# Rotary cross-attention followed by a top-8 routed expert-bias mix

A Trainium2 kernel in raw Bass, and a series of changes to it. Each change is traced through the code, then its result is given.

The kernel gives each engine its own instruction block and orders the blocks with counted semaphores. Values and keys are projected first and, but for the first group's keys, staged through DRAM, while queries are built per head group from seven block products accumulated in `bank_a`, `bank_b` and `bank_c`, with operands split into high and low parts. For each of 8 groups and 8 batches, TensorE forms scores, VectorE masks them and takes the row maximum, ScalarE exponentiates, and TensorE transposes the probabilities, applies the values and adds the output projection, which VectorE accumulates into `resid`. During the last group the `ffn` functions trail by one to three batches: they normalise `resid`, compute 64 router logits, keep the top 8 and mix expert biases into the output. Banks and buffers are reused under waits on counts such as `exp_done`, `pt_lo`, `ot_lo`, `proj_free` and `f_logit`.

## The inputs

The reference program's inputs, by name, type and shape:

~~~text
x: float32 [8, 128, 512]
ctx_4096: float32 [8, 128, 512]
pos_BxS2: int32 [8, 128]
mask_BxSxS2_ik0: int32 [8, 128, 128]
L0_xattn_Wq: float32 [512, 4096]
L0_xattn_Wk: float32 [512, 1024]
L0_xattn_Wv: float32 [512, 1024]
L0_xattn_Wo: float32 [4096, 512]
L0_ffn_router_weight: float32 [64, 512]
L0_ffn_router_bias: float32 [64]
L0_ffn_expert_bias: float32 [64, 512]
~~~

## The kernel

This version passes the check below. Parts that the changes do not touch are left out, as marked.

~~~python
from contextlib import ExitStack
import numpy as np
import concourse.bass as bass
from concourse import mybir
F32 = mybir.dt.float32
F32R = mybir.dt.float32r
BF16 = mybir.dt.bfloat16
I32 = mybir.dt.int32
ALU = mybir.AluOpType
ACT = mybir.ActivationFunctionType
X_AXIS = mybir.AxisListType.X
B, S, E = 8, 128, 512
KV, GH, D = 8, 4, 128
NX, TOP = 64, 8
MAX_POS, THETA = 512, 10000.0
EPS = 1e-5
SCALE = float(D) ** -0.5
MASKED = -(2.0**100)
P = 128
W = 512
C = E // P
T = B * S
HALF = D // 2
HB = W // S
NH = T // W
KB = KV // GH
STEPS = KV * B
FIRST = 2
PAIR = 2
HALVES = 2
A11, A12, S2, S3, S1, S4, A22 = range(7)
B11, B21, T3, B22, T1, T2, T4 = range(7)
PIECES = 4
W0, W3, W1, W2 = range(PIECES)
U_V = 0
U_K = U_V + KB * B
KK = KV * NH
Q0 = KK + 7
TABLE_AFTER = 5, 7
X_AFTER = 8
WARM = 10
KEYS = [(g, half) for g in range(KV) for half in range(NH)]
RA, RB = 2, 4
B_O = KB * C
FF = 2
WK = 4
VS, KS = 6, 4
def xattn_ffn(nc, x, ctx, pos, mask, rope, wq, wk, wv, wo, router, router_bias, expert_bias, out):
    v_dram = nc.dram_tensor("v_dram", (KV * NH * P, HB * D), F32, kind="Internal").ap()
    k_dram = nc.dram_tensor("k_dram", (KV * P, T), F32, kind="Internal").ap()
    with ExitStack() as stack:
        kib = 1024
        base = -(-nc.sbuf_base // 32) * 32
        def at(name, cols, dt, offset, parts=P):
            return nc.alloc_sbuf_tensor_at(name, [parts] + cols, dt, offset=base + int(offset * kib))
        def bank(name):
            return stack.enter_context(nc.psum_tensor(name, [P, W], F32))
        def sem(name):
            return stack.enter_context(nc.semaphore(name))
# ... lines 60 to 146 left out
        score = [bank("score0"), bank("score1")]
        probT = bank("probT")
        attnT = bank("attnT")
        outp0, bank_c = bank("outp0"), bank("bank_c")
        early_banks = [bank_a, bank_b, outp0, bank_c]
        table_bank = [score[0], score[1], probT, attnT]
        mixes = [bank_b] * (B - 2) + [score[1], score[0]]
        x_bank = [probT, attnT]
        dma_a = [sem(f"dma_a{i}") for i in range(RA)]
        dma_b = [sem(f"dma_b{i}") for i in range(RB)]
        dma_x = [sem(f"dma_x{i}") for i in range(NH)]
        dma_ctx = [sem(f"dma_ctx{i}") for i in range(NH * C)]
        dma_pos = sem("dma_pos")
# ... lines 160 to 262 left out
        def early_bank(u):
            return early_banks[u % len(early_banks)]
        def out_bank(b, last):
            return bank_c if last and b % 2 else outp0
        block = stack.enter_context(nc.Block())
        def heads(tile):
            return tile.rearrange("p (h k) -> p h k", h=GH)
        def chunks(tile):
            return tile.rearrange("p (c k) -> p c k", c=C)
        def halves(tile):
            return tile.rearrange("p (c k) -> p c k", c=HALVES)
        @block.sync
        def _(sp):
            def load_wo(g, h):
                sp.wait_ge(b_lo, B_O - RB + h + 1 + g * GH)
                sp.dma_start(ring_b[:, h, :], wo[bass.ds(g * (GH * D) + h * D, D), :]).then_inc(dma_b[h % RB], 16)
# ... lines 279 to 291 left out
            def load_wv(i):
                half, c = i // C, i % C
                sp.dma_start(ring_b[:, i % RB, :], wv[c * P:(c + 1) * P, half * W:(half + 1) * W]).then_inc(dma_b[i % RB], 16)
            def load_ctx(half, c):
                cols = slice(half * W, (half + 1) * W)
                sp.dma_start(ctx_in[:, c, cols], ctx[c * P:(c + 1) * P, cols]).then_inc(dma_ctx[half * C + c], 16)
            def load_x(half):
                rows = slice(half * HB, (half + 1) * HB)
                sp.dma_start(resid[:, rows, :], x[rows].rearrange("b s e -> s b e")).then_inc(dma_x[half], 16)
            v_tiles = v_dram.rearrange("(g n p) (b d) -> n b p g d", g=KV, n=NH, d=D)
            def store_v(i):
                half, b = i // B, i % B
                sp.wait_ge(proj_free, U_V + i + 1)
                sp.dma_start(v_tiles[b // HB, b % HB, :, half * GH:(half + 1) * GH, :],
                             heads(v_stage[:, i % VS, :])).then_inc(dma_vout[i % VS], 16)
            def store_k(k):
                g, half = KEYS[k]
                i = k - NH
                sp.wait_ge(rope_done, k + 1)
                sp.dma_start(k_dram[g * P:(g + 1) * P, half * W:(half + 1) * W], k_stage[:, i % KS, :]).then_inc(dma_kout[i % KS], 16)
            def load_v(g, half):
                sp.dma_start(v_raw[:, half, :], v_dram[bass.ds(g * (NH * P) + half * P, P), :]).then_inc(dma_v[half], 16)
            def load_k(g, half):
                cols = slice(half * W, (half + 1) * W)
                sp.dma_start(kT[:, cols], k_dram[bass.ds(g * P, P), cols]).then_inc(dma_k[half], 16)
# ... lines 317 to 328 left out
            sp.dma_start(mask_in[:, :, :], mask).then_inc(dma_mask, 16)
            sp.dma_start(ebias[0:NX, :], expert_bias).then_inc(dma_ffn, 16)
            sp.dma_start(ebias[NX:2 * NX, :], expert_bias).then_inc(dma_ffn, 16)
            for i in range(KB * B):
                store_v(i)
                if i in (B + 2, B + 4):
                    load_wk(RA + (i - B) // 2 - 1)
            sp.dma_start(routerT[:, :, :], router).then_inc(dma_router, 16)
            sp.dma_start(rbias[:, :], router_bias.unsqueeze(0).broadcast_to([P, NX])).then_inc(dma_ffn, 16)
            for i in range(VS):
                sp.wait_ge(dma_vout[i], 16 * len(range(i, KB * B, VS)))
# ... lines 340 to 383 left out
        def _(pool):
# ... lines 385 to 389 left out
            def lo_b(dst, hi, slot, count):
                pool.wait_ge(b_hi, count)
                pool.tensor_tensor(dst, ring_b[:, slot, :], hi.bitcast(F32), ALU.subtract).then_inc(b_lo, 1)
            def sum_w(dst, a, b, op, p, g, after=0):
                if after:
                    pool.wait_ge(w_summed, 4 * p + after + g * (4 * PAIR))
                pool.tensor_tensor(w_sum[:, dst - S2, :], a, b, op).then_inc(w_summed, 1)
            def sums12(p, g):
                for i in range(RA):
                    pool.wait_ge(dma_a[i], 16 * (KV // RA + p + 1) + g * (16 * PAIR))
                if p:
                    pool.wait_ge(a_lo, PIECES * p + g * (PIECES * PAIR))
                sum_w(S1, ring_a[:, 1, 0:2 * P], ring_a[:, 1, 2 * P:], ALU.add, p, g)
                sum_w(S2, w_sum[:, S1 - S2, :], ring_a[:, 0, 0:2 * P], ALU.subtract, p, g, after=1)
            def sum3(p, g):
                sum_w(S3, ring_a[:, 0, 0:2 * P], ring_a[:, 1, 0:2 * P], ALU.subtract, p, g)
            def sum4(p, g):
                sum_w(S4, ring_a[:, 0, 2 * P:], w_sum[:, 0, :], ALU.subtract, p, g, after=2)
            def lo_w(piece, p, g):
                hi, lo = w_hi[p % PAIR], w_lo[p % PAIR]
                pool.wait_ge(a_hi, PIECES * p + piece + 1 + g * (PIECES * PAIR))
                if piece == W0:
                    dst, src, top = lo[:, A11:A12 + 1], chunks(ring_a[:, 0, :]), hi[:, A11:A12 + 1]
# ... lines 413 to 418 left out
                if piece != W3:
                    dst, top = dst.rearrange("p a c k -> p (a c k)"), top.rearrange("p a c k -> p (a c k)")
                    src = src.rearrange("p a k -> p (a k)")
                pool.tensor_tensor(dst, src, top.bitcast(F32), ALU.subtract).then_inc(a_lo, 1)
            pool.memset(ident[:, :], 0.0).then_inc(ident_done, 1)
            pool.memset(power[:, :], -0.5).then_inc(power_done, 1)
            pool.wait_ge(ident_done, 1)
# ... lines 426 to 444 left out
            def sum_x(k):
# ... lines 446 to 448 left out
                if i == 0:
                    pool.wait_ge(x_copied, B)
                    pool.tensor_tensor(x_raw[:, T1, c, :], x_raw[:, T3, c, :], x_raw[:, B11, c, :], ALU.subtract).then_inc(x_summed, 1)
                elif i == 1:
                    pool.tensor_tensor(x_raw[:, T3, c, :], x_raw[:, B22, c, :], x_raw[:, T3, c, :], ALU.subtract).then_inc(x_summed, 1)
                elif i == 2:
                    pool.tensor_tensor(x_raw[:, T2, c, :], x_raw[:, B22, c, :], x_raw[:, T1, c, :], ALU.subtract).then_inc(x_summed, 1)
                else:
                    pool.tensor_tensor(x_raw[:, T4, c, :], x_raw[:, B21, c, :], x_raw[:, T2, c, :], ALU.subtract).then_inc(x_summed, 1)
            for k, (g, half) in enumerate(KEYS):
                if g == 0:
# ... lines 460 to 487 left out
            def lo_wo(g, h):
                lo_b(wo_lo[:, h, :], wo_hi[:, h, :], h, B_O + h + 1 + g * GH)
# ... lines 490 to 517 left out
            ROPE_HALF = (0, 1, 0, 0, 0, 1, 1, 1)
            def step(g, b, lead=True, last=False):
                n = b + g * B
                if last and b == 0:
                    rotate((Q0, g, B), 1)
                if b not in (0, 4) and not last:
                    rotate((Q0 + b, g, B), ROPE_HALF[b])
                if b in (0, 1):
                    lo_wo(g, 2 * b)
                    lo_wo(g, 2 * b + 1)
                if lead and not last:
                    p = (4 if b < 5 else 5)
                    if b in (2, 5):
                        sums12(p, g)
                        lo_w(W0, p, g)
                    if b in (3, 6):
                        sum3(p, g)
                        sum4(p, g)
                        lo_w(W3, p, g)
                    if b in (4, 7):
                        lo_w(W1, p, g)
                        lo_w(W2, p, g)
                if b == 3:
                    lo_v(g, 1)
                if b == 6 and not last:
                    lo_v(g + 1, 0)
                if b in (0, 4) and not last:
                    rotate((Q0 + b, g, B), ROPE_HALF[b])
                if last and b == 0:
                    pool.wait_ge(f_ebhi, 1)
                    pool.tensor_tensor(ff_eb_lo[:, :], ebias[:, :], ff_eb_hi[:, :].bitcast(F32), ALU.subtract).then_inc(f_eblo, 1)
                if last:
                    ffn(b)
                if not (last and b + FIRST >= B):
                    soften(b % 2, n + FIRST + 1)
            def ffn(b):
                if b >= 3:
                    ffn_weight(b - 3)
                if 1 <= b < B + 1:
                    ffn_rstd(b - 1)
# ... lines 558 to 591 left out
        def _(act):
# ... lines 593 to 641 left out
            def hi_b(dst, slot):
                act.activation(dst, ring_b[:, slot, :], ACT.Copy).then_inc(b_hi, 1)
# ... lines 644 to 749 left out
            def step(g, b, first=False, lead=True, last=False):
# ... lines 751 to 777 left out
                if last and b == 0:
                    act.wait_ge(dma_ffn, 48)
                    act.activation(ff_eb_hi[:, :], ebias[:, :], ACT.Copy).then_inc(f_ebhi, 1)
                if last and b == 2:
                    act.wait_ge(f_colsum, 1)
                    act.activation(ff_colsum[:, :], bank_b[:, 0:NX], ACT.Copy, scale=-1.0).then_inc(f_colsums, 1)
                if last:
                    ffn(b, 0)
# ... lines 786 to 804 left out
                if not (first and b == 0):
                    act.wait_ge(o_done, n * GH)
                act.activation(oT_hi[:, :], attnT[:, :], ACT.Copy).then_inc(ot_hi, 1)
                if b == 0:
                    for h in range(GH):
# ... lines 810 to 812 left out
                if last:
                    ffn(b, 1)
            def ffn(b, part):
                if part == 0 and b >= 3:
                    ffn_kept(b - 3)
                if part == 0 and b >= 2:
                    ffn_xT(b - 2)
                if part == 0 and b >= 3:
                    ffn_scale(b - 3)
                if part == 1 and b >= 2:
                    ffn_exp(b - 2)
            def ffn_xT(b):
                act.wait_ge(f_xT, b + 1)
                if b >= 1:
                    act.wait_ge(f_raw, b)
                act.activation(ff_xT[:, :], bank_a[:, :], ACT.Copy).then_inc(f_xTs, 1)
            def ffn_scale(b):
                act.wait_ge(f_scale, b + 1)
                act.wait_ge(f_bias, b + 1)
                if b >= FF:
                    act.wait_ge(f_out, b - FF + 1)
                act.activation(ff_y[:, b % FF, :], resid[:, b, :], ACT.Identity,
                               bias=ff_bias[:, b % 2:b % 2 + 1], scale=ff_scale[:, b % 2:b % 2 + 1]).then_inc(f_y, 1)
            def ffn_exp(b):
                act.wait_ge(f_max, b + 1)
                if b >= FF:
                    act.wait_ge(f_kept, b - FF + 1)
                    act.wait_ge(f_rsum, b - FF + 1)
                act.activation(ff_exp[:, b % FF, :], ff_logit[:, :], ACT.Exp, bias=ff_negmax[:, :],
                               accum_out=ff_sum[:, b % FF:b % FF + 1]).then_inc(f_exp, 1)
            def ffn_kept(b):
                act.wait_ge(f_keptT, b + 1)
                if b >= 1:
                    act.wait_ge(f_mix, b)
                act.activation(ff_splitT[:, :], mixes[b][:, 0:S], ACT.Copy).then_inc(f_keptTs, 1)
            for b in range(B):
                step(0, b, first=True)
            with act.Fori(1, KV - 2) as g:
                for b in range(B):
                    step(g, b)
            for b in range(B):
                step(KV - 2, b, lead=False)
            for b in range(B):
                step(KV - 1, b, last=True)
            ffn(B, 0)
            ffn(B, 1)
            ffn_xT(B - 1)
            ffn_kept(B - 2)
            ffn_scale(B - 2)
            ffn_exp(B - 1)
            ffn_kept(B - 1)
            ffn_scale(B - 1)
        @block.vector
        def _(dve):
            def times_cos(src, k, g, per, dst, half):
                dve.wait_ge(rot_done, k + 1 + g * per)
                dve.tensor_tensor(dst, src, cosT[:, half * W:(half + 1) * W], ALU.mult).then_inc(proj_free, 1)
            def add_rotated(k, g, per, src, dst):
                dve.wait_ge(sin_done, k + 1 + g * per)
                dve.wait_ge(proj_free, U_K + k + 1 + g * per)
                dve.tensor_tensor(dst, src, rot[:, k % 2, :], ALU.add).then_inc(rope_done, 1)
            dve.memset(rot[:, 0, :], 0.0).then_inc(warm_done, 1)
            dve.wait_ge(dma_pos, 16)
# ... lines 876 to 892 left out
            def copy_values(i):
                dve.wait_ge(proj_done, U_V + i + 1)
                if i >= VS:
                    dve.wait_ge(dma_vout[i % VS], 16 * (i // VS))
                dve.tensor_copy(v_stage[:, i % VS, :], early_bank(U_V + i)[:, :]).then_inc(proj_free, 1)
            def normalise_x(b):
                if b >= 2:
# ... lines 900 to 902 left out
            for i in range(KB * B):
                copy_values(i)
                if i in (3, 5):
                    half = 0 if i == 3 else 1
                    dve.wait_ge(dma_x[half], 16)
                    for b in range(half * HB, (half + 1) * HB):
                        dve.bn_stats(x_stats[:, b, :], resid[:, b, :]).then_inc(x_counted, 1)
                if i == 5:
                    dve.wait_ge(x_counted, B)
                    for b in range(B):
                        dve.bn_aggr(x_mv[:, b, :], x_stats[:, b, :]).then_inc(x_averaged, 1)
                    dve.wait_ge(x_averaged, B)
                    dve.tensor_scalar(x_var[:, :], x_mv[:, :, 1], EPS, None, ALU.add).then_inc(var_done, 1)
                if i == X_AFTER - 2:
                    dve.wait_ge(rstd_done, 1)
# ... lines 918 to 924 left out
            def lo_x(i, count):
                dve.wait_ge(x_summed, 8)
                dve.wait_ge(xhi_done, count)
                dve.tensor_tensor(x_lo[:, i, :, :].rearrange("p c k -> p (c k)"), x_raw[:, i, :, :].rearrange("p c k -> p (c k)"),
                                  x_hi[:, i, :, :].rearrange("p c k -> p (c k)").bitcast(F32), ALU.subtract).then_inc(xlo_done, 1)
            for k, (g, half) in enumerate(KEYS):
                i = k - NH
# ... lines 932 to 949 left out
            def rope_query(src, head, k, g, half, part):
                dst = qT[:, half, head, :]
                if part == 0:
                    times_cos(src, k, g, B, dst, half)
                else:
                    add_rotated(k, g, B, dst, dst)
            def make_c11(p, g, ropes=0):
                if ropes:
                    dve.wait_ge(proj_free, U_K + ropes + g * B)
                dve.wait_ge(m2_done, p + 1 + g * PAIR)
                dve.wait_ge(s_done, p + 1 + g * PAIR)
                dve.tensor_tensor(hold[:, 3 * (p % PAIR), :], bank_b[:, :], part_s[:, :], ALU.add).then_inc(c11_done, 1)
            def make_c22(p, g, ropes=0):
                if ropes:
                    dve.wait_ge(proj_free, U_K + ropes + g * B)
                dve.wait_ge(m5_done, p + 1 + g * PAIR)
                dve.wait_ge(u_done, p + 1 + g * PAIR)
                dve.tensor_tensor(hold[:, 1 + 2 * (p % PAIR), :], bank_c[:, :], part_u[:, :], ALU.add).then_inc(c22_done, 1)
            def make_c12(p, g, ropes=0):
                if ropes:
                    dve.wait_ge(proj_free, U_K + ropes + g * B)
                dve.wait_ge(m3_done, p + 1 + g * PAIR)
                dve.wait_ge(t_done, p + 1 + g * PAIR)
                dve.tensor_tensor(hold[:, 2 + 2 * (p % PAIR), :], bank_c[:, :], part_t[:, :], ALU.add).then_inc(c12_done, 1)
            def mask_scores(p, b, count):
                dve.wait_ge(qk_done, count)
                dve.scalar_tensor_tensor(heads(score[p][:, :]), heads(score[p][:, :]), SCALE,
                                         mask_bias[:, b, :].unsqueeze(1).broadcast_to([P, GH, S]),
                                         ALU.mult, ALU.add).then_inc(masked, 1)
            def row_max(p, count, first=False):
                dve.wait_ge(masked, count)
                if not first:
                    dve.wait_ge(exp_done, count - 2)
                dve.tensor_reduce(negmax[:, p, :], heads(score[p][:, :]), X_AXIS, ALU.max, negate=True).then_inc(max_done, 1)
            def invert_sums(p, count, first=False):
                dve.wait_ge(exp_done, count)
                if not first:
                    dve.wait_ge(soft_done, count - 2)
                dve.reciprocal(rsum[:, p, :], sums[:, p, :]).then_inc(rsum_done, 1)
            def accumulate(b, count, first, last):
                dve.wait_ge(o_done, count * GH)
                if not first:
                    dve.wait_ge(acc_done, count - B)
                dve.tensor_tensor(resid[:, b, :], resid[:, b, :], out_bank(b, last)[:, :], ALU.add).then_inc(acc_done, 1)
            def lo_p(n, first=False):
                dve.wait_ge(pt_hi, n + 1)
                if not first:
                    dve.wait_ge(pv_done, n)
                dve.tensor_tensor(pT_lo[:, :], probT[:, :], pT_hi[:, :].bitcast(F32), ALU.subtract).then_inc(pt_lo, 1)
            def lo_o(n, first=False):
                dve.wait_ge(ot_hi, n + 1)
                if not first:
                    dve.wait_ge(o_done, n * GH)
                dve.tensor_tensor(oT_lo[:, :], attnT[:, :], oT_hi[:, :].bitcast(F32), ALU.subtract).then_inc(ot_lo, 1)
            for i in range(KS):
                dve.wait_ge(dma_kout[i], 16 * len(range(i, KK - NH, KS)))
# ... lines 1006 to 1009 left out
            rope_query(bank_a[:, :], 2, KK + 1, 0, 0, 0)
            make_c12(0, 0)
            rope_query(None, 2, KK + 1, 0, 0, 1)
            make_c11(1, 0)
            rope_query(hold[:, 3, :], 1, KK + 2, 0, 0, 0)
            rope_query(None, 1, KK + 2, 0, 0, 1)
            make_c22(1, 0, KK + 3)
            rope_query(bank_a[:, :], 3, KK + 3, 0, 0, 0)
            make_c12(1, 0)
            rope_query(None, 3, KK + 3, 0, 0, 1)
            make_c11(2, 0, KK + 1)
            mask_scores(0, 0, 1)
            row_max(0, 1, True)
            rope_query(hold[:, 1, :], 2, KK + 4, 0, 1, 0)
            mask_scores(1, 1, 2)
            row_max(1, 2, True)
            rope_query(None, 2, KK + 4, 0, 1, 1)
# ... lines 1027 to 1032 left out
            ROPES = {1: (4, 1, 1), 2: (0, 0, 0), 3: (3, 1, 0), 5: (1, 2, 1), 6: (2, 0, 1), 7: (3, 3, 1)}
            def step(g, b, first=False, lead=True, last=False):
                n = b + g * B
                ahead = not (last and b + FIRST >= B)
                if not last:
                    if b == 0:
                        make_c22(2, g, Q0 - 2)
                    if b == 1:
                        make_c12(2, g, Q0 - 1)
                    if b == 2:
                        dve.wait_ge(rope_done, Q0 + 1 + g * B)
                        make_c11(3, g)
                    if b == 4:
                        make_c22(3, g, Q0 + 4)
                    if b == 5:
                        make_c12(3, g, Q0 + 2)
                    if b == 6 and lead:
                        make_c11(4, g, Q0 + 3)
                if ahead:
                    mask_scores(b % 2, (b + FIRST) % B, n + FIRST + 1)
                if last and b == 0:
                    rope_query(hold[:, 4, :], 1, Q0, g, 1, 0)
                if not last:
                    if b == 1:
                        add_rotated(Q0, g, B, hold[:, 3, :], qT[:, 0, 2, :])
                    if b == 5:
                        add_rotated(Q0 + 4, g, B, qT[:, 0, 3, :], qT[:, 0, 3, :])
                    if b in ROPES:
                        slot, head, half = ROPES[b]
                        rope_query(hold[:, slot, :], head, Q0 + b, g, half, 0)
                if last:
                    ffn(b, 0)
                lo_p(n, first and b == 0)
                if ahead:
                    row_max(b % 2, n + FIRST + 1)
                if last and b == 0:
                    rope_query(None, 1, Q0, g, 1, 1)
                if not last and b in ROPES:
                    rope_query(None, head, Q0 + b, g, half, 1)
                if not (first and b == 0):
                    accumulate((b - 1) % B, n, first, last and b > 0)
                if last:
                    ffn(b, 1)
                if ahead:
                    invert_sums(b % 2, n + FIRST + 1)
                if not last:
                    if b == 0:
                        dve.wait_ge(proj_free, U_K + Q0 + g * B)
                        times_cos(bank_a[:, :], Q0, g, B, hold[:, 3, :], 0)
                    if b == 4:
                        times_cos(bank_a[:, :], Q0 + 4, g, B, qT[:, 0, 3, :], 0)
                lo_o(n, first and b == 0)
                if last:
                    ffn(b, 2)
            def ffn(b, part):
                if part == 0 and b >= 3:
                    ffn_keep(b - 3)
                if part == 1 and b >= 1:
                    ffn_stats(b - 1)
                if part == 2 and b >= 2:
                    ffn_max(b - 2)
                if part == 2 and b >= 3:
                    ffn_out(b - 3)
            def ffn_stats(b):
                dve.wait_ge(acc_done, B * (KV - 1) + b + 1)
                dve.bn_stats(ff_stats[:, :], resid[:, b, :]).then_inc(f_stats, 1)
                dve.wait_ge(f_stats, b + 1)
                if b >= 1:
                    dve.wait_ge(f_mr, b)
                dve.bn_aggr(ff_mv[:, :], ff_stats[:, :]).then_inc(f_mv, 1)
                dve.wait_ge(f_mv, b + 1)
                if b >= 1:
                    dve.wait_ge(f_rstd, b)
                dve.tensor_scalar(ff_var[:, :], ff_mv[:, 1:2], EPS, None, ALU.add).then_inc(f_var, 1)
            def ffn_max(b):
                dve.wait_ge(f_mr, b + 1)
                if b == 0:
                    dve.wait_ge(f_colsums, 1)
                    dve.wait_ge(dma_ffn, 48)
                dve.scalar_tensor_tensor(ff_shift[:, b % 2, :], ff_colsum[:, :], ff_mr[:, b % 2:b % 2 + 1], rbias[:, :],
                                         ALU.mult, ALU.add).then_inc(f_shift, 1)
                dve.wait_ge(f_shift, b + 1)
                dve.wait_ge(f_rstd, b + 1)
                dve.wait_ge(f_raw, b + 1)
                if b >= 1:
                    dve.wait_ge(f_exp, b)
                dve.scalar_tensor_tensor(ff_logit[:, :], bank_a[:, 0:NX], ff_rstd[:, b % 2:b % 2 + 1], ff_shift[:, b % 2, :],
                                         ALU.mult, ALU.add).then_inc(f_logit, 1)
                dve.wait_ge(f_logit, b + 1)
                dve.tensor_reduce(ff_negmax[:, :], ff_logit[:, :], X_AXIS, ALU.max, negate=True).then_inc(f_max, 1)
            def ffn_keep(b):
                exp, rest = ff_exp[:, b % FF, :], ff_rest[:, b % FF, :]
                dve.wait_ge(f_exp, b + 1)
                dve.max(ff_top[:, :], exp).then_inc(f_top, 1)
                dve.wait_ge(f_top, b + 1)
                dve.match_replace(rest, ff_top[:, :], exp, 0.0).then_inc(f_rest, 1)
                if b >= 2:
                    dve.wait_ge(f_out, b - 1)
                dve.reciprocal(ff_rsum[:, b % FF:b % FF + 1], ff_sum[:, b % FF:b % FF + 1]).then_inc(f_rsum, 1)
                dve.wait_ge(f_rest, b + 1)
                dve.tensor_tensor(ff_kept[:, :], exp, rest, ALU.subtract).then_inc(f_kept, 1)
                if b >= 1:
                    dve.wait_ge(f_weight, b)
                dve.tensor_reduce(ff_kept_sum[:, :], ff_top[:, :], X_AXIS, ALU.add).then_inc(f_ksum, 1)
                dve.wait_ge(f_kept, b + 1)
                if b >= 1:
                    dve.wait_ge(f_keptT, b)
                dve.tensor_copy(ff_split[:, 0, :], ff_kept[:, :]).then_inc(f_khi, 1)
                dve.wait_ge(f_khi, b + 1)
                dve.tensor_tensor(ff_split[:, 1, :], ff_kept[:, :], ff_split[:, 0, :].bitcast(F32), ALU.subtract).then_inc(f_klo, 1)
            def ffn_out(b):
                dve.wait_ge(f_y, b + 1)
                if b >= 2:
                    dve.wait_ge(dma_out[b % 2], 16 * (b // 2))
                dve.wait_ge(f_mix, b + 1)
                dve.scalar_tensor_tensor(ff_out[:, b % 2, :], mixes[b][:, :], ff_rsum[:, b % FF:b % FF + 1], ff_y[:, b % FF, :],
                                         ALU.mult, ALU.add).then_inc(f_out, 1)
# ... lines 1150 to 1152 left out
                for b in range(B):
                    step(g, b)
            for b in range(B):
                step(KV - 2, b, lead=False)
            for b in range(B):
                step(KV - 1, b, last=True)
            ffn(B, 0)
            accumulate(B - 1, STEPS, False, True)
            ffn(B, 1)
            ffn_max(B - 2)
            ffn_keep(B - 2)
            ffn_out(B - 3)
            ffn_max(B - 1)
            ffn_keep(B - 1)
            ffn_out(B - 2)
            ffn_out(B - 1)
        @block.tensor
        def _(pe):
            def pair(ps, operands, start, stop):
                s_hi, s_lo, m_hi, m_lo = operands
                pe.matmul(ps, s_hi, m_hi, start=start, stop=False)
                pe.matmul(ps, s_hi, m_lo, start=False, stop=False)
                return pe.matmul(ps, s_lo, m_hi, start=False, stop=stop)
            def three(ps, pairs):
                for i, operands in enumerate(pairs):
                    last = pair(ps, operands, i == 0, i == len(pairs) - 1)
                return last
            def product(ps, r, i, j, start, stop):
                for c in range(HALVES):
                    w, m = (w_hi[r][:, i, c, :], w_lo[r][:, i, c, :]), (x_hi[:, j, c, :], x_lo[:, j, c, :])
                    pe.matmul(ps[:, :], w[0], m[0], start=start and c == 0, stop=False, skip_group_check=True)
                    pe.matmul(ps[:, :], w[0], m[1], start=False, stop=False, skip_group_check=True)
                    last = pe.matmul(ps[:, :], w[1], m[0], start=False, stop=stop and c == HALVES - 1, skip_group_check=True)
                return last
            def wait_piece(piece, p, g):
                pe.wait_ge(a_lo, PIECES * p + piece + 1 + g * (PIECES * PAIR))
            def m1(p, g, free):
                wait_piece(W0, p, g)
                pe.wait_ge(proj_free, free + g * B)
                product(bank_a, p % PAIR, A11, B11, True, False).then_inc(m1_done, 1)
            def m2(p, g):
                wait_piece(W0, p, g)
                if p:
                    pe.wait_ge(c11_done, p + g * PAIR)
                product(bank_b, p % PAIR, A12, B21, True, True).then_inc(m2_done, 1)
            def m6(p, g):
                wait_piece(W1, p, g)
                pe.wait_ge(s_done, p + 1 + g * PAIR)
                product(bank_a, p % PAIR, S2, T2, False, False).then_inc(m6_done, 1)
            def m7(p, g):
                wait_piece(W1, p, g)
                pe.wait_ge(t_done, p + 1 + g * PAIR)
                product(bank_a, p % PAIR, S3, T3, False, False).then_inc(m7_done, 1)
            def m5(p, g):
                wait_piece(W2, p, g)
                if p:
                    pe.wait_ge(c12_done, p + g * PAIR)
                product(bank_c, p % PAIR, S1, T1, True, False).then_inc(m5_done, 1)
            def m4(p, g):
                wait_piece(W3, p, g)
                pe.wait_ge(u_done, p + 1 + g * PAIR)
                product(bank_a, p % PAIR, A22, T4, False, True).then_inc(m4_done, 1)
            def m3(p, g):
                wait_piece(W2, p, g)
                pe.wait_ge(c22_done, p + 1 + g * PAIR)
                product(bank_c, p % PAIR, S4, B22, False, True).then_inc(m3_done, 1)
            def transpose_table(half):
                for b in range(half * HB, (half + 1) * HB):
                    pe.wait_ge(dma_table[b], 16)
                for kind in range(2):
                    i = 2 * half + kind
                    for b in range(HB):
                        last = pe.transpose(table_bank[i][:, b * S:(b + 1) * S], table[:, half * HB + b, kind * D:(kind + 1) * D],
                                            ident[:, :])
                    last.then_inc(table_ps, 1)
# ... lines 1228 to 1256 left out
            for i in range(len(early_banks), KB * B):
# ... lines 1258 to 1261 left out
                if i == HB:
                    pe.wait_ge(ctx_lo, 2 * C)
                pe.wait_ge(proj_free, u - len(early_banks) + 1)
                rows = slice(b * S, (b + 1) * S)
                three(early_bank(u)[:, :], [(ctxT_hi[:, c, rows], ctxT_lo[:, c, rows],
# ... lines 1267 to 1273 left out
            for k, (g, half) in enumerate(KEYS):
                u = U_K + k
                if half == 0:
                    pe.wait_ge(k_lo, g + 1)
                pe.wait_ge(proj_free, u - len(early_banks) + 1)
                cols = slice(half * W, (half + 1) * W)
                three(early_bank(u)[:, :], [(wk_hi[:, g % WK, c, :], wk_lo[:, g % WK, c, :],
                                             ctxT_hi[:, c, cols], ctxT_lo[:, c, cols]) for c in range(C)]).then_inc(proj_done, 1)
            def scores(b0, g, first=False, last=False):
                p, b = b0 % 2, b0 % B
                half, group = b // HB, b0 // B
                pe.wait_ge(rope_done, KK + (half + 1) * GH + (half if not last else 0) + group * B + g * B)
                if not first:
                    pe.wait_ge(exp_done, b0 - 1 + g * B)
                if not (isinstance(g, int) and g + group == 0):
                    pe.wait_ge(dma_k[half], group * 16 + g * 16)
                for h in range(GH):
                    last = pe.matmul(score[p][:, h * S:(h + 1) * S], qT[:, half, h, b % HB * S:(b % HB + 1) * S],
                                     kT[:, b * S:(b + 1) * S], start=True, stop=True)
                last.then_inc(qk_done, 1)
            def output(b, n, first, fresh, g, last, before_last=None):
                ps = out_bank(b, last)
                pe.wait_ge(ot_lo, n + 1)
                if not first:
                    pe.wait_ge(acc_done, n - 1 if last and b else n)
                for h in range(GH):
                    if fresh:
                        pe.wait_ge(b_lo, B_O + h + 1 + g * GH)
                    cols = slice(h * S, (h + 1) * S)
                    w = (wo_hi[:, h, :], wo_lo[:, h, :])
                    if before_last and h == GH - 1:
                        before_last()
                    pe.matmul(ps[:, :], oT_hi[:, cols], w[0], start=h == 0, stop=False)
                    pe.matmul(ps[:, :], oT_hi[:, cols], w[1], start=False, stop=False)
                    pe.matmul(ps[:, :], oT_lo[:, cols], w[0], start=False, stop=h == GH - 1).then_inc(o_done, 1)
            def step(g, b, first=False, lead=True, last=False):
                n = b + g * B
                if not (last and b + FIRST >= B):
                    scores(b + FIRST, g, last=last)
                pe.wait_ge(soft_done, n + 1)
                if not (first and b == 0):
                    pe.wait_ge(pt_lo, n)
                for h in range(GH):
                    ins = pe.transpose(probT[:, h * S:(h + 1) * S], probs[:, b % 2, h, :], ident[:, :])
                ins.then_inc(pt_done, 1)
                if not last:
                    if b == 0:
                        m4(2, g)
                    if b == 1:
                        m1(3, g, U_K + Q0 + 1)
                    if b == 2:
                        m6(3, g)
                    if b == 3:
                        m7(3, g)
                    if b == 4:
                        m4(3, g)
                    if lead:
                        if b == 5:
                            m1(4, g, U_K + Q0 + 5)
                        if b == 6:
                            m6(4, g)
                        if b == 7:
                            m7(4, g)
                if not (first and b == 0):
                    output((b - 1) % B, n - 1, first and b == 1, b == 1, g, last and b > 0, (lambda: ffn(b, 0)) if last else None)
                pe.wait_ge(pt_lo, n + 1)
                if b % HB == 0:
                    pe.wait_ge(vlo_done, b // HB + 1 + g * NH)
                if not (first and b == 0):
                    pe.wait_ge(ot_lo, n)
                cols = slice(b % HB * D, (b % HB + 1) * D)
                three(attnT[:, :], [(v_hi[:, b // HB, cols], v_lo[:, b // HB, cols], pT_hi[:, :], pT_lo[:, :])]).then_inc(pv_done, 1)
                if not last:
                    if b == 0:
                        m3(2, g)
                    if b == 1:
                        m2(3, g)
                    if b == 3:
                        m5(3, g)
                    if b == 4:
                        m3(3, g)
                    if lead:
                        if b == 5:
                            m2(4, g)
                        if b == 7:
                            m5(4, g)
                if last and b == 1:
                    ffn_colsum()
                if last:
                    ffn(b, 1)
            def ffn(b, part):
                if part == 0 and b >= 2:
                    ffn_xT(b - 2)
                if part == 0 and b >= 3:
                    ffn_kept(b - 3)
                if part == 1 and b >= 2:
                    ffn_logits(b - 2)
                if part == 1 and b >= 3:
                    ffn_mix(b - 3)
# ... lines 1373 to 1377 left out
                    last = pe.matmul(bank_b[:, 0:NX], ones[:, :], routerT[:, c, :], start=c == 0, stop=c == C - 1)
                last.then_inc(f_colsum, 1)
            def ffn_xT(b):
                pe.wait_ge(acc_done, B * (KV - 1) + b + 1)
                if b == 0:
                    pe.wait_ge(proj_free, U_K + Q0 + 5 + (KV - 2) * B)
                else:
                    pe.wait_ge(f_logit, b)
                for c in range(C):
                    last = pe.transpose(bank_a[:, c * P:(c + 1) * P], resid[:, b, c * P:(c + 1) * P], ident[:, :])
                last.then_inc(f_xT, 1)
            def ffn_logits(b):
                pe.wait_ge(f_xTs, b + 1)
                for c in range(C):
                    last = pe.matmul(bank_a[:, 0:NX], ff_xT[:, c * P:(c + 1) * P], routerT[:, c, :], start=c == 0, stop=c == C - 1)
                last.then_inc(f_raw, 1)
            def ffn_kept(b):
                pe.wait_ge(f_klo, b + 1)
                if b == 0:
                    pe.wait_ge(f_colsums, 1)
                elif b < B - 2:
                    pe.wait_ge(f_out, b)
                else:
                    pe.wait_ge(exp_done, STEPS)
                pe.transpose(mixes[b][:, 0:S], ff_split[:, :, :].rearrange("p a k -> p (a k)").bitcast(F32), ident[:, :]).then_inc(f_keptT, 1)
            def ffn_mix(b):
                pe.wait_ge(f_keptTs, b + 1)
                if b == 0:
                    pe.wait_ge(f_ebhi, 1)
                    pe.wait_ge(f_eblo, 1)
                pe.matmul(mixes[b][:, :], ff_splitT[:, :], ff_eb_hi[:, :], start=True, stop=False)
                pe.matmul(mixes[b][:, :], ff_splitT[:, :], ff_eb_lo[:, :], start=False, stop=True).then_inc(f_mix, 1)
            pe.wait_ge(xlo_done, 7)
            m1(0, 0, U_K + KK - 3)
            pe.wait_ge(proj_free, U_K + KK - 2)
            m2(0, 0)
            m6(0, 0)
            pe.wait_ge(proj_free, U_K + KK)
            m5(0, 0)
            m7(0, 0)
# ... lines 1418 to 1436 left out
                for b in range(B):
                    step(g, b)
            for b in range(B):
                step(KV - 2, b, lead=False)
            for b in range(B):
                step(KV - 1, b, last=True)
            output(B - 1, STEPS - 1, False, False, KV - 1, True, lambda: ffn(B, 0))
            ffn(B, 1)
            ffn_xT(B - 1)
            ffn_kept(B - 2)
            ffn_logits(B - 1)
            ffn_mix(B - 2)
            ffn_kept(B - 1)
            ffn_mix(B - 1)
def rope_table():
    inv = (np.float32(1.0) / np.float32(THETA) ** (np.arange(0, D, 2, dtype=np.float32) / np.float32(D))).astype(np.float32)
    angle = np.arange(MAX_POS, dtype=np.float32)[:, None] * inv[None, :]
    cos, sin = np.cos(angle), np.sin(angle)
    return np.concatenate([cos, cos, -sin, sin], axis=1).astype(np.float32)
def kernel(x, ctx_4096, pos_BxS2, mask_BxSxS2_ik0, L0_xattn_Wq, L0_xattn_Wk, L0_xattn_Wv, L0_xattn_Wo,
# ... lines 1457 to 1459 left out
    def tiled(w, n):
        return w.reshape(C, P, n, D).transpose(2, 1, 0, 3).reshape(n, P, C * D)
# ... lines 1462 to 1477 left out
    ins = [nc.dram_tensor(k, a.shape, mybir.dt.from_np(a.dtype), kind="ExternalInput").ap() for k, a in arrays.items()]
    out = nc.dram_tensor("out", (B, S, E), F32, kind="ExternalOutput").ap()
# ... lines 1480 to 1482 left out
~~~

## The check

Each version is built for the chip and then run in the instruction-level simulator with its race detector on. The run must end, and the outputs must be finite and agree with the reference within bounds. A version can fail by a data race (a PSUM bank conflict among them), a semaphore race, a deadlock, NaN or inf, wrong values, a read of memory that it has not written, or a refusal by the build. The simulator fills memory that was never written with NaN and refuses most reads of bytes that still belong to an earlier tile.

## Change 1, to the kernel above

~~~diff
--- before.py
+++ after.py
@@ -150,7 +150,8 @@
         outp0, bank_c = bank("outp0"), bank("bank_c")
         early_banks = [bank_a, bank_b, outp0, bank_c]
         table_bank = [score[0], score[1], probT, attnT]
-        mixes = [bank_b] * (B - 2) + [score[1], score[0]]
+        mixes = [bank_b] * (B - 2) + [score[1], attnT]
+        logit_bank = [bank_a] * (B - 2) + [score[0], probT]
         x_bank = [probT, attnT]
         dma_a = [sem(f"dma_a{i}") for i in range(RA)]
         dma_b = [sem(f"dma_b{i}") for i in range(RB)]
@@ -825,7 +826,7 @@
                 act.wait_ge(f_xT, b + 1)
                 if b >= 1:
                     act.wait_ge(f_raw, b)
-                act.activation(ff_xT[:, :], bank_a[:, :], ACT.Copy).then_inc(f_xTs, 1)
+                act.activation(ff_xT[:, :], logit_bank[b][:, :], ACT.Copy).then_inc(f_xTs, 1)
             def ffn_scale(b):
                 act.wait_ge(f_scale, b + 1)
                 act.wait_ge(f_bias, b + 1)
@@ -854,12 +855,14 @@
                 step(KV - 2, b, lead=False)
             for b in range(B):
                 step(KV - 1, b, last=True)
-            ffn(B, 0)
-            ffn(B, 1)
+            ffn_xT(B - 2)
+            ffn_kept(B - 3)
+            ffn_exp(B - 2)
+            ffn_scale(B - 3)
             ffn_xT(B - 1)
             ffn_kept(B - 2)
+            ffn_exp(B - 1)
             ffn_scale(B - 2)
-            ffn_exp(B - 1)
             ffn_kept(B - 1)
             ffn_scale(B - 1)
         @block.vector
@@ -1116,7 +1119,7 @@
                 dve.wait_ge(f_raw, b + 1)
                 if b >= 1:
                     dve.wait_ge(f_exp, b)
-                dve.scalar_tensor_tensor(ff_logit[:, :], bank_a[:, 0:NX], ff_rstd[:, b % 2:b % 2 + 1], ff_shift[:, b % 2, :],
+                dve.scalar_tensor_tensor(ff_logit[:, :], logit_bank[b][:, 0:NX], ff_rstd[:, b % 2:b % 2 + 1], ff_shift[:, b % 2, :],
                                          ALU.mult, ALU.add).then_inc(f_logit, 1)
                 dve.wait_ge(f_logit, b + 1)
                 dve.tensor_reduce(ff_negmax[:, :], ff_logit[:, :], X_AXIS, ALU.max, negate=True).then_inc(f_max, 1)
@@ -1156,13 +1159,13 @@
                 step(KV - 2, b, lead=False)
             for b in range(B):
                 step(KV - 1, b, last=True)
-            ffn(B, 0)
+            ffn_keep(B - 3)
+            ffn_max(B - 2)
             accumulate(B - 1, STEPS, False, True)
-            ffn(B, 1)
-            ffn_max(B - 2)
+            ffn_stats(B - 1)
             ffn_keep(B - 2)
+            ffn_max(B - 1)
             ffn_out(B - 3)
-            ffn_max(B - 1)
             ffn_keep(B - 1)
             ffn_out(B - 2)
             ffn_out(B - 1)
@@ -1291,7 +1294,7 @@
                     last = pe.matmul(score[p][:, h * S:(h + 1) * S], qT[:, half, h, b % HB * S:(b % HB + 1) * S],
                                      kT[:, b * S:(b + 1) * S], start=True, stop=True)
                 last.then_inc(qk_done, 1)
-            def output(b, n, first, fresh, g, last, before_last=None):
+            def output(b, n, first, fresh, g, last, between=None):
                 ps = out_bank(b, last)
                 pe.wait_ge(ot_lo, n + 1)
                 if not first:
@@ -1301,8 +1304,8 @@
                         pe.wait_ge(b_lo, B_O + h + 1 + g * GH)
                     cols = slice(h * S, (h + 1) * S)
                     w = (wo_hi[:, h, :], wo_lo[:, h, :])
-                    if before_last and h == GH - 1:
-                        before_last()
+                    if between:
+                        between(h)
                     pe.matmul(ps[:, :], oT_hi[:, cols], w[0], start=h == 0, stop=False)
                     pe.matmul(ps[:, :], oT_hi[:, cols], w[1], start=False, stop=False)
                     pe.matmul(ps[:, :], oT_lo[:, cols], w[0], start=False, stop=h == GH - 1).then_inc(o_done, 1)
@@ -1335,7 +1338,7 @@
                         if b == 7:
                             m7(4, g)
                 if not (first and b == 0):
-                    output((b - 1) % B, n - 1, first and b == 1, b == 1, g, last and b > 0, (lambda: ffn(b, 0)) if last else None)
+                    output((b - 1) % B, n - 1, first and b == 1, b == 1, g, last and b > 0, (lambda h: ffn(b, 0) if h == GH - 1 else None) if last else None)
                 pe.wait_ge(pt_lo, n + 1)
                 if b % HB == 0:
                     pe.wait_ge(vlo_done, b // HB + 1 + g * NH)
@@ -1389,7 +1392,7 @@
             def ffn_logits(b):
                 pe.wait_ge(f_xTs, b + 1)
                 for c in range(C):
-                    last = pe.matmul(bank_a[:, 0:NX], ff_xT[:, c * P:(c + 1) * P], routerT[:, c, :], start=c == 0, stop=c == C - 1)
+                    last = pe.matmul(logit_bank[b][:, 0:NX], ff_xT[:, c * P:(c + 1) * P], routerT[:, c, :], start=c == 0, stop=c == C - 1)
                 last.then_inc(f_raw, 1)
             def ffn_kept(b):
                 pe.wait_ge(f_klo, b + 1)
@@ -1397,8 +1400,10 @@
                     pe.wait_ge(f_colsums, 1)
                 elif b < B - 2:
                     pe.wait_ge(f_out, b)
+                elif b == B - 2:
+                    pe.wait_ge(exp_done, STEPS)
                 else:
-                    pe.wait_ge(exp_done, STEPS)
+                    pe.wait_ge(ot_lo, STEPS)
                 pe.transpose(mixes[b][:, 0:S], ff_split[:, :, :].rearrange("p a k -> p (a k)").bitcast(F32), ident[:, :]).then_inc(f_keptT, 1)
             def ffn_mix(b):
                 pe.wait_ge(f_keptTs, b + 1)
@@ -1440,11 +1445,17 @@
                 step(KV - 2, b, lead=False)
             for b in range(B):
                 step(KV - 1, b, last=True)
-            output(B - 1, STEPS - 1, False, False, KV - 1, True, lambda: ffn(B, 0))
-            ffn(B, 1)
+            def tail(h):
+                if h == 1:
+                    ffn_xT(B - 2)
+                if h == GH - 1:
+                    ffn_logits(B - 2)
+                    ffn_kept(B - 3)
+            output(B - 1, STEPS - 1, False, False, KV - 1, True, tail)
+            ffn_mix(B - 3)
             ffn_xT(B - 1)
+            ffn_logits(B - 1)
             ffn_kept(B - 2)
-            ffn_logits(B - 1)
             ffn_mix(B - 2)
             ffn_kept(B - 1)
             ffn_mix(B - 1)
~~~

The change moves the last two batches' logits to `score[0]` and `probT` through `logit_bank`, moves the last mix to `attnT`, and reorders the tails of three engines. Two things are to be checked: whether the bank that ScalarE's `ffn_xT` copies is the one that TensorE's `ffn_xT` transposes into, and whether `ffn_logits` writes `score[0]` and `probT` only after their last attention readers.

TensorE's `ffn_xT` keeps `pe.transpose(bank_a[:, c * P:(c + 1) * P], ...)` for all eight batches. ScalarE's now issues `act.activation(ff_xT[:, :], logit_bank[b][:, :], ACT.Copy)`. Between them stands `f_xT`, at 7 for b = 6 and 8 for b = 7; it orders time and names no bank. For b = 6 the copied bank is `score[0]`, last filled with the masked scores of batch 6. For b = 7 it is `probT`, holding the transposed probabilities of batch 7. So `ff_xT` receives attention data in place of the transposed `resid`.

For the writes, VectorE passes `exp_done` at 64 in `invert_sums(1, 64)` at b = 5, before `accumulate` raises `acc_done` to 63. `ffn_xT(6)` waits for that 63, and `ffn_logits(6)` follows it. TensorE also passes `pt_lo` at 64 in step 7, ahead of `ffn_logits(7)`. Both banks are written late enough.

The router logits of batches 6 and 7 are therefore computed in good order from the wrong operand, and their expert mixes come out wrong.

Verdict: it gives wrong values.

Result: the version gave wrong values.

~~~text
output 0 (8, 128, 512): relative error 7.997e-02 (under 2e-2 is asked for); farthest at (7, 38, 106): 8.882227897644043 for 12.485069274902344
~~~

## Change 2, to the kernel above

~~~diff
--- before.py
+++ after.py
@@ -150,7 +150,8 @@
         outp0, bank_c = bank("outp0"), bank("bank_c")
         early_banks = [bank_a, bank_b, outp0, bank_c]
         table_bank = [score[0], score[1], probT, attnT]
-        mixes = [bank_b] * (B - 2) + [score[1], score[0]]
+        mixes = [bank_b] * (B - 2) + [score[1], attnT]
+        logit_bank = [bank_a] * (B - 2) + [score[0], probT]
         x_bank = [probT, attnT]
         dma_a = [sem(f"dma_a{i}") for i in range(RA)]
         dma_b = [sem(f"dma_b{i}") for i in range(RB)]
@@ -854,12 +855,14 @@
                 step(KV - 2, b, lead=False)
             for b in range(B):
                 step(KV - 1, b, last=True)
-            ffn(B, 0)
-            ffn(B, 1)
+            ffn_xT(B - 2)
+            ffn_kept(B - 3)
+            ffn_exp(B - 2)
+            ffn_scale(B - 3)
             ffn_xT(B - 1)
             ffn_kept(B - 2)
+            ffn_exp(B - 1)
             ffn_scale(B - 2)
-            ffn_exp(B - 1)
             ffn_kept(B - 1)
             ffn_scale(B - 1)
         @block.vector
@@ -1116,7 +1119,7 @@
                 dve.wait_ge(f_raw, b + 1)
                 if b >= 1:
                     dve.wait_ge(f_exp, b)
-                dve.scalar_tensor_tensor(ff_logit[:, :], bank_a[:, 0:NX], ff_rstd[:, b % 2:b % 2 + 1], ff_shift[:, b % 2, :],
+                dve.scalar_tensor_tensor(ff_logit[:, :], logit_bank[b][:, 0:NX], ff_rstd[:, b % 2:b % 2 + 1], ff_shift[:, b % 2, :],
                                          ALU.mult, ALU.add).then_inc(f_logit, 1)
                 dve.wait_ge(f_logit, b + 1)
                 dve.tensor_reduce(ff_negmax[:, :], ff_logit[:, :], X_AXIS, ALU.max, negate=True).then_inc(f_max, 1)
@@ -1156,13 +1159,13 @@
                 step(KV - 2, b, lead=False)
             for b in range(B):
                 step(KV - 1, b, last=True)
-            ffn(B, 0)
+            ffn_keep(B - 3)
+            ffn_max(B - 2)
             accumulate(B - 1, STEPS, False, True)
-            ffn(B, 1)
-            ffn_max(B - 2)
+            ffn_stats(B - 1)
             ffn_keep(B - 2)
+            ffn_max(B - 1)
             ffn_out(B - 3)
-            ffn_max(B - 1)
             ffn_keep(B - 1)
             ffn_out(B - 2)
             ffn_out(B - 1)
@@ -1291,7 +1294,7 @@
                     last = pe.matmul(score[p][:, h * S:(h + 1) * S], qT[:, half, h, b % HB * S:(b % HB + 1) * S],
                                      kT[:, b * S:(b + 1) * S], start=True, stop=True)
                 last.then_inc(qk_done, 1)
-            def output(b, n, first, fresh, g, last, before_last=None):
+            def output(b, n, first, fresh, g, last, between=None):
                 ps = out_bank(b, last)
                 pe.wait_ge(ot_lo, n + 1)
                 if not first:
@@ -1301,8 +1304,8 @@
                         pe.wait_ge(b_lo, B_O + h + 1 + g * GH)
                     cols = slice(h * S, (h + 1) * S)
                     w = (wo_hi[:, h, :], wo_lo[:, h, :])
-                    if before_last and h == GH - 1:
-                        before_last()
+                    if between:
+                        between(h)
                     pe.matmul(ps[:, :], oT_hi[:, cols], w[0], start=h == 0, stop=False)
                     pe.matmul(ps[:, :], oT_hi[:, cols], w[1], start=False, stop=False)
                     pe.matmul(ps[:, :], oT_lo[:, cols], w[0], start=False, stop=h == GH - 1).then_inc(o_done, 1)
@@ -1335,7 +1338,7 @@
                         if b == 7:
                             m7(4, g)
                 if not (first and b == 0):
-                    output((b - 1) % B, n - 1, first and b == 1, b == 1, g, last and b > 0, (lambda: ffn(b, 0)) if last else None)
+                    output((b - 1) % B, n - 1, first and b == 1, b == 1, g, last and b > 0, (lambda h: ffn(b, 0) if h == GH - 1 else None) if last else None)
                 pe.wait_ge(pt_lo, n + 1)
                 if b % HB == 0:
                     pe.wait_ge(vlo_done, b // HB + 1 + g * NH)
@@ -1381,15 +1384,19 @@
                 pe.wait_ge(acc_done, B * (KV - 1) + b + 1)
                 if b == 0:
                     pe.wait_ge(proj_free, U_K + Q0 + 5 + (KV - 2) * B)
+                elif b < B - 2:
+                    pe.wait_ge(f_logit, b)
+                elif b == B - 2:
+                    pe.wait_ge(exp_done, STEPS)
                 else:
-                    pe.wait_ge(f_logit, b)
+                    pe.wait_ge(pt_lo, STEPS)
                 for c in range(C):
-                    last = pe.transpose(bank_a[:, c * P:(c + 1) * P], resid[:, b, c * P:(c + 1) * P], ident[:, :])
+                    last = pe.transpose(logit_bank[b][:, c * P:(c + 1) * P], resid[:, b, c * P:(c + 1) * P], ident[:, :])
                 last.then_inc(f_xT, 1)
             def ffn_logits(b):
                 pe.wait_ge(f_xTs, b + 1)
                 for c in range(C):
-                    last = pe.matmul(bank_a[:, 0:NX], ff_xT[:, c * P:(c + 1) * P], routerT[:, c, :], start=c == 0, stop=c == C - 1)
+                    last = pe.matmul(logit_bank[b][:, 0:NX], ff_xT[:, c * P:(c + 1) * P], routerT[:, c, :], start=c == 0, stop=c == C - 1)
                 last.then_inc(f_raw, 1)
             def ffn_kept(b):
                 pe.wait_ge(f_klo, b + 1)
@@ -1397,8 +1404,10 @@
                     pe.wait_ge(f_colsums, 1)
                 elif b < B - 2:
                     pe.wait_ge(f_out, b)
+                elif b == B - 2:
+                    pe.wait_ge(exp_done, STEPS)
                 else:
-                    pe.wait_ge(exp_done, STEPS)
+                    pe.wait_ge(ot_lo, STEPS)
                 pe.transpose(mixes[b][:, 0:S], ff_split[:, :, :].rearrange("p a k -> p (a k)").bitcast(F32), ident[:, :]).then_inc(f_keptT, 1)
             def ffn_mix(b):
                 pe.wait_ge(f_keptTs, b + 1)
@@ -1440,11 +1449,17 @@
                 step(KV - 2, b, lead=False)
             for b in range(B):
                 step(KV - 1, b, last=True)
-            output(B - 1, STEPS - 1, False, False, KV - 1, True, lambda: ffn(B, 0))
-            ffn(B, 1)
+            def tail(h):
+                if h == 1:
+                    ffn_xT(B - 2)
+                if h == GH - 1:
+                    ffn_logits(B - 2)
+                    ffn_kept(B - 3)
+            output(B - 1, STEPS - 1, False, False, KV - 1, True, tail)
+            ffn_mix(B - 3)
             ffn_xT(B - 1)
+            ffn_logits(B - 1)
             ffn_kept(B - 2)
-            ffn_logits(B - 1)
             ffn_mix(B - 2)
             ffn_kept(B - 1)
             ffn_mix(B - 1)
~~~

The change gives the last two batches `score[0]` and `probT` as `logit_bank`, puts the last mix in `attnT`, adds waits for these banks, and reorders three engines' tails. Two things are to be checked: whether the waits on `exp_done`, `pt_lo` and `ot_lo` cover the last attention readers of those banks, and whether ScalarE's `ffn_xT` copies the bank that TensorE's `ffn_xT` fills.

`exp_done` counts one per step: `scores` waits for `b0 - 1 + g * B` before refilling a bank. At `STEPS` = 64 it covers step 62 on `score[0]` and step 63 on `score[1]`. `lo_p` of step 63 waits for `pt_hi` at 64, reads `probT` and raises `pt_lo` to 64. `lo_o` of step 63 waits for `ot_hi` at 64, the count of ScalarE's copy of `attnT`, reads `attnT` and raises `ot_lo` to 64. The three waits cover the last attention readers.

TensorE's `ffn_xT` fills `logit_bank[b]`, so batch 6 lands in `score[0]` and batch 7 in `probT`. ScalarE's function still reads `act.activation(ff_xT[:, :], bank_a[:, :], ACT.Copy)`. Its waits, `f_xT` at 7 and 8 and `f_raw` at 6 and 7, are met, but the bank is another one.

`bank_a` was last written for batch 5: transposes over 512 columns, then `ffn_logits(5)` over columns 0 to 63. Batches 6 and 7 both multiply that leftover by `routerT`, so their logits, top-8 choice and output are wrong.

Verdict: it gives wrong values.

Result: the version gave wrong values.

~~~text
output 0 (8, 128, 512): relative error 2.222e-02 (under 2e-2 is asked for); farthest at (7, 47, 361): -1.1772785186767578 for -0.4779873490333557
~~~

## Change 3, to the kernel above

~~~diff
--- before.py
+++ after.py
@@ -1077,7 +1077,6 @@
                     invert_sums(b % 2, n + FIRST + 1)
                 if not last:
                     if b == 0:
-                        dve.wait_ge(proj_free, U_K + Q0 + g * B)
                         times_cos(bank_a[:, :], Q0, g, B, hold[:, 3, :], 0)
                     if b == 4:
                         times_cos(bank_a[:, :], Q0 + 4, g, B, qT[:, 0, 3, :], 0)
~~~

The change removes VectorE's wait on `proj_free` before the `times_cos` that writes `hold[:, 3, :]` at `b == 0` of a step. Two things are to be checked: whether the previous `times_cos` has finished reading `hold[:, 3, :]` when this one overwrites it, and whether the remaining wait on `rot_done` ensures that `bank_a` holds the finished product.

`U_K` is 16 and `Q0` is 23, so the deleted wait asks `proj_free` for 39 + 8g, a count VectorE raises itself in `copy_values` and `times_cos`. For g ≥ 1 the previous reader of `hold[:, 3, :]` is the `times_cos` at b = 7 of the group before, through the entry `(3, 3, 1)`. The `add_rotated` that follows it on VectorE waits for 16 + 30 + 1 + 8(g - 1) = 39 + 8g, the same count. For g = 0, `row_max` waits for `masked` at 3, raised by the step's own `mask_scores`. The Trainium skill's PSUM page calls VectorE's queue strict FIFO, so every earlier read is over. The overwrite is ordered.

`bank_a` collects `m1`, `m6`, `m7` and `m4`, and none of them raises `proj_free`. The deleted wait was already met when reached and ordered no TensorE write. `times_cos` keeps its wait on `rot_done` at 24 + 8g, the count of this very tile. Its own increment, to 40 + 8g, is what `m1(3, g, U_K + Q0 + 1)` awaits before restarting the bank.

Verdict: it passes the check.

Result: the version passed the check.

## Change 4, to the kernel above

~~~diff
--- before.py
+++ after.py
@@ -1156,13 +1156,13 @@
                 step(KV - 2, b, lead=False)
             for b in range(B):
                 step(KV - 1, b, last=True)
-            ffn(B, 0)
+            ffn_keep(B - 3)
+            ffn_max(B - 2)
             accumulate(B - 1, STEPS, False, True)
-            ffn(B, 1)
-            ffn_max(B - 2)
+            ffn_stats(B - 1)
             ffn_keep(B - 2)
+            ffn_max(B - 1)
             ffn_out(B - 3)
-            ffn_max(B - 1)
             ffn_keep(B - 1)
             ffn_out(B - 2)
             ffn_out(B - 1)
~~~

The change reorders VectorE's tail, putting `ffn_max(B - 2)` ahead of the last `accumulate` and `ffn_max(B - 1)` ahead of `ffn_out(B - 3)`. Two things are to be checked: whether `f_raw` can reach `B - 1` before the last `accumulate` increments `acc_done`, and whether `f_raw` can reach `B` before `ffn_out(B - 3)` increments `f_out`.

`ffn_max(B - 2)` waits for `f_raw` at 7, raised by `ffn_logits(6)`. Ahead of that on TensorE stand `output` for batch 7 (`ot_lo` 64, `acc_done` 62), `ffn_xT(6)` (`acc_done` 63, `f_logit` 6) and `ffn_kept(5)` (`f_klo` 6, `f_out` 5). VectorE's step 7 and the leading `ffn_keep(B - 3)` supply these. `f_xTs` at 7 comes from ScalarE behind its `ffn_kept(5)`, which needs `f_keptT` 6 and `f_mix` 5. Nothing in the chain asks for `acc_done` 64, so `f_raw` reaches 7 first.

`ffn_max(B - 1)` waits for `f_raw` at 8. TensorE passes `ffn_mix(5)`, `ffn_xT(7)` (`acc_done` 64, `f_logit` 7) and `ffn_kept(6)`, which takes the `exp_done` branch because `f_out` is waited for only when `b < B - 2`. ScalarE reaches `ffn_xT(7)` behind `ffn_scale(5)`, with `f_out` at 4, and `ffn_exp(6)`, with `f_max` at 7. None needs `f_out` 6. VectorE first asks for 6 in `ffn_keep(B - 1)`, which stands behind `ffn_out(B - 3)`. No circle forms.

Verdict: it passes the check.

Result: the version passed the check.

## Change 5, to the kernel above

~~~diff
--- before.py
+++ after.py
@@ -150,7 +150,8 @@
         outp0, bank_c = bank("outp0"), bank("bank_c")
         early_banks = [bank_a, bank_b, outp0, bank_c]
         table_bank = [score[0], score[1], probT, attnT]
-        mixes = [bank_b] * (B - 2) + [score[1], score[0]]
+        mixes = [bank_b] * (B - 2) + [score[1], attnT]
+        logit_bank = [bank_a] * (B - 2) + [score[0], probT]
         x_bank = [probT, attnT]
         dma_a = [sem(f"dma_a{i}") for i in range(RA)]
         dma_b = [sem(f"dma_b{i}") for i in range(RB)]
~~~

The change moves the last batch's entry in `mixes` from `score[0]` to `attnT` and defines a list `logit_bank`. Two things are to be checked: whether all reads of `attnT` for the last attention step end before `ffn_kept(B - 1)`, which itself waits on `exp_done`, transposes into it, and whether every writer and reader of the last mix takes its bank from `mixes[b]`.

`attnT` is last filled by `three(attnT[:, :], ...)` in step 63. Two reads follow: ScalarE's `act.activation(oT_hi[:, :], attnT[:, :], ACT.Copy)`, which raises `ot_hi` to 64, and VectorE's `lo_o`, which waits for `ot_hi` at `n + 1` = 64 and raises `ot_lo` to 64. TensorE's tail begins with `output(B - 1, STEPS - 1, ...)`, whose wait is `pe.wait_ge(ot_lo, n + 1)`, again 64. `ffn_kept(B - 1)` stands behind that wait in TensorE's own program, so both reads are complete before its transpose, although its own waits name only `f_klo` and `exp_done`.

The last mix has four accesses: TensorE's `pe.transpose(mixes[b][:, 0:S], ...)`, ScalarE's copy from `mixes[b][:, 0:S]`, the two matmuls of `ffn_mix` into `mixes[b][:, :]`, and VectorE's read of `mixes[b][:, :]` in `ffn_out`. All index the list, so all four move to `attnT` together, ordered by `f_keptT`, `f_keptTs` and `f_mix` at 8. `logit_bank` is read by no function; logits stay in `bank_a` on every side.

Verdict: it passes the check.

Result: the version passed the check.
